# A change to a kernel

A Trainium2 kernel in Tile for eight cores. Each change is traced through the code before it is run; then its result is given, and at the end why.

## The inputs

From the reference program:

~~~python
kernel_name = 'mk_rec_standalone_d1_rec_r8_cb001e'
_drawn_inputs = setup_float32
def setup_float32(seed: int=0):
    np.random.seed(seed)
    _w = jnp.asarray
    def _rec_inputs():
        import jax
        import jax.numpy as jnp
        _rk = jax.random.key(0)
        r_inputs = -0.000849101 + 1.0004 * jax.random.normal(jax.random.fold_in(_rk, 1), (512, 39, 16), jnp.float32)
        return r_inputs
    r_inputs = _rec_inputs()
    def _L0_rec_setup():
        import jax, jax.numpy as jnp
        import numpy as np
        B, F0, D = (256, 39, 16)
        LAYER_SIZES = [128, 128, 128]
        key = jax.random.key(0)
        ks = jax.random.split(key, 1 + 2 * len(LAYER_SIZES))
        inputs = jax.random.normal(ks[0], (B, F0, D), dtype=jnp.float32)
        out = {'inputs': inputs}
        field_nums = [F0]
        for i, size in enumerate(LAYER_SIZES):
            fk = field_nums[-1]
            fan_in = F0 * fk
            scale = np.sqrt(2.0 / (fan_in + size)).astype(np.float32)
            out[f'w{i}'] = jax.random.normal(ks[1 + 2 * i], (F0, fk, size), dtype=jnp.float32) * scale
            out[f'b{i}'] = jnp.zeros((size,), dtype=jnp.float32)
            field_nums.append(size // 2)
        return out
    _L0_rec_all = _L0_rec_setup()
    _L0_rec_in = {k: v for k, v in _L0_rec_all.items() if k in ('w0', 'w1', 'w2', 'b0', 'b1', 'b2')}
    del _L0_rec_all
    return {'r_inputs': r_inputs, 'L0_rec_w0': _L0_rec_in['w0'], 'L0_rec_w1': _L0_rec_in['w1'], 'L0_rec_w2': _L0_rec_in['w2'], 'L0_rec_b0': _L0_rec_in['b0'], 'L0_rec_b1': _L0_rec_in['b1'], 'L0_rec_b2': _L0_rec_in['b2']}
def setup_float32(seed=0):
    import zlib
    import numpy as np
    out = dict(_drawn_inputs(seed))
    spreads = {'L0_rec_b0': (0.0, 0.1), 'L0_rec_b1': (0.0, 0.1), 'L0_rec_b2': (0.0, 0.1)}
    factors = {}
    for name, (base, spread) in spreads.items():
        noise = np.random.default_rng([zlib.crc32(name.encode()), seed]).standard_normal(out[name].shape)
        drawn = base * np.exp(spread * noise) if base else spread * noise
        out[name] = jnp.asarray(drawn.astype(out[name].dtype))
    for name, factor in factors.items():
        out[name] = (out[name] * factor).astype(out[name].dtype)
    return out
def setup_inputs():
    return {k: jnp.asarray(v).astype(jnp.bfloat16) for k, v in setup_float32(0).items()}
~~~

## The kernel

This version passes the check below.

~~~python
import concourse.bass as bass
import ml_dtypes
import numpy as np
from concourse import mybir
BF = mybir.dt.bfloat16
F32 = mybir.dt.float32
ALU = mybir.AluOpType
ACTF = mybir.ActivationFunctionType
AX = mybir.AxisListType
EQ = ALU.is_equal
BLOC = 64
NC = 4
NB = BLOC // NC
N = NB * 16
H = BLOC // 2
FIELDS = [list(range(a, a + 15, 2)) for a in (0, 1, 16, 17)] + [list(range(31, 39))]
XA, XB, XP, GG = 0, 2, 7, 9
def input_shard_spec():
    return {"r_inputs": (("core_a", "core_b", "hbm"), None, None)}
def tables():
    tab = np.zeros((49, 11, 128), np.float32)
    spare = [(i, list(range(i, 7))[a:a + 2]) for i in range(7) for a in range(0, 7 - i, 2)]
    for kl in range(16):
        i, js = spare[kl]
        for h8 in range(8):
            p = 8 * kl + h8
            for g in range(2):
                tab[2 * kl + g, XA + g, p] = 1
                if h8:
                    tab[2 * kl + g, XP + g, p] = 1
                elif g < len(js):
                    j = js[g]
                    tab[32 + j, XP + g, p] = 1
                    tab[7 * i + j, GG + g, p] = 1
                    tab[7 * j + i, GG + g, p] = 1
            for t in range(5):
                tab[FIELDS[t][h8] if t < 4 or h8 else 32 + i, XB + t, p] = 1
    return tab.astype(ml_dtypes.bfloat16)
def kernel(tc, ins, outs):
    nc = tc.nc
    x, out = ins["r_inputs"], outs[0]
    w0, w1, w2 = ins["L0_rec_w0"], ins["L0_rec_w1"], ins["L0_rec_w2"]
    bs = [ins["L0_rec_b0"], ins["L0_rec_b1"], ins["L0_rec_b2"]]
    tab_d = nc.inline_tensor(tables())
    with tc.sbuf_pool(name="c", bufs=1) as cp, tc.sbuf_pool(name="zp", bufs=12) as zp, \
            tc.tile_pool(name="dr", bufs=1, space=bass.MemoryType.DRAM) as dr, \
            tc.tile_pool(name="pz", bufs=2, space=bass.MemoryType.PSUM) as pz, \
            tc.tile_pool(name="pb", bufs=4, space=bass.MemoryType.PSUM) as pb, \
            tc.tile_pool(name="ps", bufs=1, space=bass.MemoryType.PSUM) as ps, \
            tc.manual_schedule():
        x0 = cp.tile([39, BLOC, 16], BF, name="x0")
        tab = cp.tile([49, 11, 128], BF, name="tab")
        xs = dr.tile([39, H * 16], BF, name="xs")
        w0s = cp.tile([128, 5, 2, 128], BF, name="w0s")
        wT = cp.tile([128, 4, 128], BF, name="wT")
        w0c = cp.tile([49, 128], BF, name="w0c")
        w4 = cp.tile([128, 2, 128], BF, name="w4")
        bb = cp.tile([128, 3], BF, name="bb")
        bias = cp.tile([128, 3], F32, name="bias")
        wl = [cp.tile([128, 5, 4, 128], BF, name=f"wl{i}") for i in range(2)]
        xb = cp.tile([128, 2, 5, 2 * N], BF, name="xb")
        xa = cp.tile([128, 2, 2, 2 * N], BF, name="xa")
        xp = cp.tile([128, 2, 2, 2 * N], BF, name="xp")
        r = [cp.tile([128, BLOC, 16], BF, name=f"r{i}") for i in range(3)]
        xk = [cp.tile([128, 4, BLOC * 16], BF, name=f"xk{i}") for i in range(2)]
        S = [cp.tile([128, BLOC], BF, name=f"S{i}") for i in range(3)]
        one = cp.tile([128, 1], BF, name="one")
        warm = cp.tile([128, 512], BF, name="warm")
        ident = cp.tile([128, 128], BF, name="ident")
        idm = cp.tile([128, 16, 8], BF, name="idm")
        mask = cp.tile([128, 1], F32, name="mask")
        pre = cp.tile([1, 1], BF, name="pre")
        x0f = x0[:].rearrange("p b d -> p (b d)")
        idmf = idm[:].rearrange("p k h -> p (k h)")
        def cols(c):
            return slice(c * N, (c + 1) * N)
        def at(tile, s, c):
            return tile[:, c // 2, s, (c % 2) * N:(c % 2 + 1) * N]
        def fields(w, t):
            f = FIELDS[t]
            return w[f[0]:f[-1] + 1:f[1] - f[0]]
        def ldx(eng, lo, hi):
            eng.dma_start(out=x0[:, lo:hi], in_=x[lo:hi].rearrange("b h d -> h b d"))
        def ldw0(eng, t):
            if t in (1, 3):
                eng.dma_start(out=w0s[:, t, 1], in_=fields(w0, t)[:, 1:32:2, :].rearrange("h k s -> k h s"))
            else:
                eng.dma_start(out=w0s[:, t].rearrange("p g s -> p (g s)"),
                              in_=fields(w0, t)[:, 0:32, :].rearrange("h (k g) s -> k h (g s)", g=2))
        def ldwT(eng, i):
            if i < 2:
                eng.dma_start(out=wT[:, i], in_=w0[1:32:2, 16 * i:16 * i + 15:2, :])
            else:
                eng.dma_start(out=wT[:, i], in_=w0[i - 2:32:2, 31:39, :])
        def ldw(eng, i, t):
            eng.dma_start(out=wl[i][:, t].rearrange("p g s -> p (g s)"),
                          in_=fields((w1, w2)[i], t).rearrange("h (k g) s -> k h (g s)", g=4))
        nc.vector.memset(one[:], 1.0)
        nc.vector.memset(warm[:], 0.0)
        ldx(nc.sync, 0, NB)
        nc.sync.dma_start(out=tab[:], in_=tab_d[:])
        nc.sync.dma_start(out=xs[:].rearrange("h (b d) -> h b d", d=16), in_=x[H:].rearrange("b h d -> h b d"))
        ldx(nc.sync, NB, H)
        for t in range(4):
            ldw0(nc.sync, t)
        nc.gpsimd.affine_select(out=ident[:], in_=one[:].to_broadcast([128, 128]), pattern=[[-1, 128]], base=0,
                                channel_multiplier=1, compare_op=EQ, fill=0.0)
        ldwT(nc.gpsimd, 0)
        ldwT(nc.gpsimd, 1)
        nc.gpsimd.tensor_copy(idm[:], ident[:].rearrange("p (k h) -> p k h", h=8))
        nc.gpsimd.memset(idm[:, :, 0], 0.0)
        ldw0(nc.gpsimd, 4)
        ldwT(nc.gpsimd, 2)
        ldwT(nc.gpsimd, 3)
        nc.gpsimd.dma_start(out=w0c[:], in_=w0[32:39, 32:39, :])
        for i in range(3):
            nc.gpsimd.dma_start(out=bb[:, i:i + 1], in_=bs[i][:].rearrange("(s o) -> s o", o=1))
        nc.vector.memset(S[0][0:64], 0.0)
        nc.vector.memset(S[1][0:64], 0.0)
        nc.scalar.activation(pre[:], one[0:1, :], ACTF.Relu)
        pw = ps.tile([128, 512], F32, name="s")
        for _ in range(4):
            nc.tensor.matmul(pw[:], warm[:, 0:128], warm[:], start=True, stop=True)
        def rep(us, q, dst, copy):
            w = q.stop - q.start
            p = pb.tile([128, 512], F32, name="pb")
            for i, u in enumerate(us):
                nc.tensor.matmul(p[:, i * w:(i + 1) * w], tab[0:39, u], x0f[:, q], start=True, stop=True)
            copy(dst, p[:, 0:len(us) * w] if len(us) == 1 else p[:].rearrange("p (u n) -> p u n", u=len(us)))
        act, dve = nc.scalar.copy, nc.vector.tensor_copy
        def rep_xa(c, copy):
            rep((XA, XA + 1), cols(c), at(xa, slice(0, 2), c), copy)
        def rep_xb(c, t, copy):
            rep((XB + t, XB + t + 2), cols(c), at(xb, slice(t, t + 3, 2), c), copy)
        def rep_xp(c, copy):
            rep((XP, XP + 1), cols(c), at(xp, slice(0, 2), c), copy)
        def rep_x4(c, copy):
            rep((XB + 4,), cols(c), at(xb, 4, c), copy)
        def mult(eng, dst, a, b):
            eng.tensor_tensor(dst, a, b, op=ALU.mult)
        def prod0(c, part, eng):
            if part == 0:
                zt = zp.tile([128, 2, 2, N], BF, name="zt")
                mult(eng, zt[:], at(xb, slice(0, 3, 2), c).unsqueeze(2).to_broadcast([128, 2, 2, N]),
                     at(xa, slice(0, 2), c).unsqueeze(1).to_broadcast([128, 2, 2, N]))
                return [(w0s[:, 2 * i, g], zt[:, i, g]) for i in range(2) for g in range(2)]
            zt = zp.tile([128, 2, N], BF, name="zs")
            if part == 1:
                mult(eng, zt[:], at(xb, slice(1, 4, 2), c), at(xa, slice(1, 2), c).to_broadcast([128, 2, N]))
                return [(w0s[:, 2 * i + 1, 1], zt[:, i]) for i in range(2)]
            mult(eng, zt[:], at(xb, slice(4, 5), c).to_broadcast([128, 2, N]), at(xp, slice(0, 2), c))
            return [(w4[:, g], zt[:, g]) for g in range(2)]
        def prod(li, c, t, eng):
            q = cols(c)
            zt = zp.tile([128, 4, N], BF, name="zt")
            mult(eng, zt[:], at(xb, slice(t, t + 1), c).to_broadcast([128, 4, N]), xk[li - 1][:, :, q])
            return [(wl[li - 1][:, t, g], zt[:, g]) for g in range(4)]
        def mm(z, pairs, first=False, last=False):
            for i, (w, m) in enumerate(pairs):
                nc.tensor.matmul(z[:], w, m, start=first and i == 0, stop=last and i == len(pairs) - 1)
        def relu(z, li, c):
            nc.scalar.activation(r[li][:, c * NB:(c + 1) * NB].rearrange("p b d -> p (b d)"), z[:], ACTF.Relu, bias=bias[:, li:li + 1])
        def spread(li, c, engs):
            rf = r[li][:].rearrange("p b d -> p (b d)")
            for g in range(4):
                engs[g].dma_start(out=xk[li][:, g, cols(c)], in_=rf[g:64:4, cols(c)].unsqueeze(1).to_broadcast([16, 8, N]))
        def zero():
            return pz.tile([128, N], F32, name="z")
        def dsum(li, c):
            lo = 64 if li < 2 else 0
            with nc.allow_low_precision("f32 sum of 16, rounded once to the output type"):
                nc.vector.tensor_reduce(S[li][lo:128, c * NB:(c + 1) * NB], r[li][lo:128, c * NB:(c + 1) * NB], AX.X, ALU.add)
        def asum(li, b):
            nc.scalar.activation(r[li][64:128, b], r[li][64:128, b], ACTF.Relu, accum_out=S[li][64:128, b:b + 1])
        SP4 = [nc.sync] * 4
        rep_xa(0, dve)
        rep_xb(0, 0, act)
        rep_xb(0, 1, act)
        rep_xp(0, act)
        rep_x4(0, act)
        a0 = prod0(0, 0, nc.vector)
        nc.vector.tensor_tensor(w0s[:, 0:3:2, 1], w0s[:, 0:3:2, 1], wT[:, 0:2], op=ALU.add)
        a1 = prod0(0, 1, nc.vector)
        a2 = prod0(0, 2, nc.vector)
        rep_xa(1, dve)
        z0 = zero()
        mm(z0, a0, first=True)
        rep_xb(1, 0, act)
        mm(z0, a1)
        rep_xb(1, 1, act)
        p4 = ps.tile([128, 512], F32, name="s")
        nc.tensor.matmul(p4[:, 0:256], idmf, w0s[:, 4].rearrange("p g s -> p (g s)"), start=True, stop=False)
        nc.tensor.matmul(p4[:, 0:256], idmf, wT[:, 2:4].rearrange("p g s -> p (g s)"), start=False, stop=False)
        for g in range(2):
            nc.tensor.matmul(p4[:, 128 * g:128 * g + 128], tab[0:49, GG + g], w0c[:], start=False, stop=g == 1)
        act(w4[:].rearrange("p g s -> p (g s)"), p4[:, 0:256])
        nc.gpsimd.tensor_copy(bias[:], bb[:])
        mm(z0, a2, last=True)
        rep_xp(1, act)
        relu(z0, 0, 0)
        rep_x4(1, act)
        nc.sync.dma_start(out=xa[:, 1].rearrange("p g n -> p (g n)"), in_=xs[0:32].rearrange("(k g) n -> k (g n)", g=2).unsqueeze(1).to_broadcast([16, 8, 4 * N]))
        nc.sync.dma_start(out=x0f[:, 2 * N:], in_=xs[:])
        for a in range(2):
            nc.sync.dma_start(out=xb[:, 1, 2 * a:2 * a + 2].rearrange("p g n -> p (g n)"), in_=xs[16 * a:16 * a + 16].rearrange("(h q) n -> h (q n)", q=2).unsqueeze(0).to_broadcast([16, 8, 4 * N]))
        spread(0, 0, [nc.sync, nc.sync, nc.gpsimd, nc.gpsimd])
        for t in range(5):
            ldw((nc.sync, nc.gpsimd)[t % 2], 0, t)
        b0 = prod0(1, 0, nc.vector)
        b1 = prod0(1, 1, nc.vector)
        b2 = prod0(1, 2, nc.vector)
        z1 = zero()
        mm(z1, b0, first=True)
        mm(z1, b1)
        mm(z1, b2, last=True)
        relu(z1, 0, 1)
        spread(0, 1, SP4)
        h = slice(2 * N, 4 * N)
        for u, dst in ((XP, xp[:, 1, 0]), (XP + 1, xp[:, 1, 1]), (XB + 4, xb[:, 1, 4])):
            rep((u,), h, dst, act)
        with nc.allow_low_precision("0/1"):
            nc.vector.tensor_reduce(mask[:], idmf, AX.X, ALU.max)
        dsum(0, 0)
        for c in (2, 3):
            z = zero()
            a = prod0(c, 0, nc.vector)
            b = prod0(c, 1, nc.vector)
            d = prod0(c, 2, nc.gpsimd)
            mm(z, a, first=True)
            mm(z, b)
            mm(z, d, last=True)
            relu(z, 0, c)
            spread(0, c, SP4)
        for i in range(2):
            if i:
                for t in range(5):
                    ldw(nc.sync, 1, t)
        sums = [(0, b) for b in range(16, 64)] + [(1, b) for b in range(0, 64)]
        done = 0
        mine = [cp.tile([BLOC, 128], BF, name=f"mine{i}") for i in range(3)]
        every = [cp.tile([BLOC, 8, 128], BF, name=f"every{i}") for i in range(3)]
        orow = out[:, :].rearrange("(r b) s -> b r s", r=8)
        def send(i, n, rows, c0):
            act(mine[i][0:n], tp[0:n, 0:128])
            with tc.collective(replica_groups=[list(range(8))], shared_outs=[every[i][0:n]], sems=1) as cc:
                (recv,) = cc.sems
                inc = cc.remote_dma_broadcast_einops(every[i][0:n], mine[i][0:n], remote_sem=recv, repeat="R p f -> S p R f")
                cc.wait_inc(recv, inc, acquire=[every[i][0:n]])
            nc.sync.dma_start(out=orow[rows, :, c0:c0 + 128], in_=every[i][0:n])
        for li in (1, 2):
            for c in range(NC):
                z = zero()
                ts = [0, 1, 2, 3, 4]
                ps_ = {}
                for t in ts:
                    if c == 0 and t == 4:
                        nc.vector.tensor_scalar(wl[li - 1][:, 4], wl[li - 1][:, 4], mask[:], None, op0=ALU.mult)
                    ps_[t] = prod(li, c, t, nc.gpsimd if t == 3 else nc.vector)
                order = [0, 1, 2, 4, 3]
                for n, t in enumerate(order):
                    mm(z, ps_[t], first=n == 0, last=n == 4)
                relu(z, li, c)
                if li == 1:
                    spread(1, c, SP4)
                    if c == 3:
                        dsum(0, 1)
                else:
                    dsum(2, c)
                if li == 1 and c < 3:
                    dsum(0, c + 1)
                if li == 2:
                    dsum(1, c)
                    if c == 3:
                        pass
        tp = ps.tile([128, 512], F32, name="s")
        for i in range(2):
            nc.tensor.matmul(tp[0:64, 64 * i:64 * i + 64], S[i][:], ident[:, 64:128], start=True, stop=True)
        send(0, 64, slice(0, 64), 0)
        tp = ps.tile([128, 512], F32, name="s")
        nc.tensor.matmul(tp[0:64, 0:128], S[2][:], ident[:], start=True, stop=True)
        send(2, 64, slice(0, 64), 128)
~~~

## The check

Each version is built for the chip and then run in the instruction-level simulator with its race detector on. The run must end, and the outputs must be finite and agree with the reference within bounds. A version can fail by a data race, a semaphore race, a deadlock, NaN or inf, wrong values, a read of memory that it has not written, or a refusal by the build. The simulator fills memory that was never written with NaN and refuses most reads of bytes that still belong to an earlier tile. Tile gives a tile its slot at its first write; tiles of one tag take their slots in the order in which the code first writes them, while other ready work may be reordered; a deadlock over slots is found when the kernel is built. The race detector takes semaphore waits and drains, with what follows from them, as order. Queue order serves between TensorE's matmuls and transposes, except in the row-tile case below; on another engine it does not order a compute instruction's write after an earlier compute instruction's read, whatever the distance. It also counts as data races, when nothing orders them, two engines on one PSUM bank and 32-partition quadrant, reads included; two matmuls from different row tiles of one tiling mode into one bank and quadrant; and two Pool instructions in which different Q7 cores both read or both write the same 16 partitions, the cores being counted from each operand's start partition. A wait on an engine's compute instruction covers its earlier compute instructions. Most reads of SBUF or PSUM bytes last written under another tensor's name are refused, padding included.

## Change 1, to the kernel above

~~~diff
--- before.py
+++ after.py
@@ -45,7 +45,7 @@
     with tc.sbuf_pool(name="c", bufs=1) as cp, tc.sbuf_pool(name="zp", bufs=12) as zp, \
             tc.tile_pool(name="dr", bufs=1, space=bass.MemoryType.DRAM) as dr, \
             tc.tile_pool(name="pz", bufs=2, space=bass.MemoryType.PSUM) as pz, \
-            tc.tile_pool(name="pb", bufs=4, space=bass.MemoryType.PSUM) as pb, \
+            tc.tile_pool(name="pb", bufs=5, space=bass.MemoryType.PSUM) as pb, \
             tc.tile_pool(name="ps", bufs=1, space=bass.MemoryType.PSUM) as ps, \
             tc.manual_schedule():
         x0 = cp.tile([39, BLOC, 16], BF, name="x0")
@@ -62,10 +62,9 @@
         xa = cp.tile([128, 2, 2, 2 * N], BF, name="xa")
         xp = cp.tile([128, 2, 2, 2 * N], BF, name="xp")
         r = [cp.tile([128, BLOC, 16], BF, name=f"r{i}") for i in range(3)]
-        xk = [cp.tile([128, 4, BLOC * 16], BF, name=f"xk{i}") for i in range(2)]
+        xk = [cp.tile([128, NC, 4, N], BF, name=f"xk{i}") for i in range(2)]
         S = [cp.tile([128, BLOC], BF, name=f"S{i}") for i in range(3)]
         one = cp.tile([128, 1], BF, name="one")
-        warm = cp.tile([128, 512], BF, name="warm")
         ident = cp.tile([128, 128], BF, name="ident")
         idm = cp.tile([128, 16, 8], BF, name="idm")
         mask = cp.tile([128, 1], F32, name="mask")
@@ -96,31 +95,33 @@
             eng.dma_start(out=wl[i][:, t].rearrange("p g s -> p (g s)"),
                           in_=fields((w1, w2)[i], t).rearrange("h (k g) s -> k h (g s)", g=4))
         nc.vector.memset(one[:], 1.0)
-        nc.vector.memset(warm[:], 0.0)
         ldx(nc.sync, 0, NB)
         nc.sync.dma_start(out=tab[:], in_=tab_d[:])
         nc.sync.dma_start(out=xs[:].rearrange("h (b d) -> h b d", d=16), in_=x[H:].rearrange("b h d -> h b d"))
         ldx(nc.sync, NB, H)
-        for t in range(4):
+        for t in (0, 2, 1, 3):
             ldw0(nc.sync, t)
-        nc.gpsimd.affine_select(out=ident[:], in_=one[:].to_broadcast([128, 128]), pattern=[[-1, 128]], base=0,
-                                channel_multiplier=1, compare_op=EQ, fill=0.0)
         ldwT(nc.gpsimd, 0)
         ldwT(nc.gpsimd, 1)
-        nc.gpsimd.tensor_copy(idm[:], ident[:].rearrange("p (k h) -> p k h", h=8))
-        nc.gpsimd.memset(idm[:, :, 0], 0.0)
         ldw0(nc.gpsimd, 4)
         ldwT(nc.gpsimd, 2)
         ldwT(nc.gpsimd, 3)
+        def ldbias(i):
+            nc.gpsimd.dma_start(out=bb[:, i:i + 1], in_=bs[i][:].rearrange("(s o) -> s o", o=1))
         nc.gpsimd.dma_start(out=w0c[:], in_=w0[32:39, 32:39, :])
-        for i in range(3):
-            nc.gpsimd.dma_start(out=bb[:, i:i + 1], in_=bs[i][:].rearrange("(s o) -> s o", o=1))
+        ldbias(0)
+        nc.gpsimd.affine_select(out=ident[:], in_=one[:].to_broadcast([128, 128]), pattern=[[-1, 128]], base=0,
+                                channel_multiplier=1, compare_op=EQ, fill=0.0)
+        nc.gpsimd.tensor_copy(idm[:], ident[:].rearrange("p (k h) -> p k h", h=8))
+        nc.gpsimd.memset(idm[:, :, 0], 0.0)
         nc.vector.memset(S[0][0:64], 0.0)
         nc.vector.memset(S[1][0:64], 0.0)
         nc.scalar.activation(pre[:], one[0:1, :], ACTF.Relu)
-        pw = ps.tile([128, 512], F32, name="s")
-        for _ in range(4):
-            nc.tensor.matmul(pw[:], warm[:, 0:128], warm[:], start=True, stop=True)
+        def busy(n):
+            pw = ps.tile([128, 512], F32, name="s")
+            for _ in range(n):
+                nc.tensor.matmul(pw[:], one[:].to_broadcast([128, 128]), one[:].to_broadcast([128, 512]), start=True, stop=True)
+        busy(6)
         def rep(us, q, dst, copy):
             w = q.stop - q.start
             p = pb.tile([128, 512], F32, name="pb")
@@ -153,7 +154,7 @@
         def prod(li, c, t, eng):
             q = cols(c)
             zt = zp.tile([128, 4, N], BF, name="zt")
-            mult(eng, zt[:], at(xb, slice(t, t + 1), c).to_broadcast([128, 4, N]), xk[li - 1][:, :, q])
+            mult(eng, zt[:], at(xb, slice(t, t + 1), c).to_broadcast([128, 4, N]), xk[li - 1][:, c])
             return [(wl[li - 1][:, t, g], zt[:, g]) for g in range(4)]
         def mm(z, pairs, first=False, last=False):
             for i, (w, m) in enumerate(pairs):
@@ -163,7 +164,14 @@
         def spread(li, c, engs):
             rf = r[li][:].rearrange("p b d -> p (b d)")
             for g in range(4):
-                engs[g].dma_start(out=xk[li][:, g, cols(c)], in_=rf[g:64:4, cols(c)].unsqueeze(1).to_broadcast([16, 8, N]))
+                engs[g].dma_start(out=xk[li][:, c, g], in_=rf[g:64:4, cols(c)].unsqueeze(1).to_broadcast([16, 8, N]))
+        def spread_out(li, c):
+            scr = dr.tile([64, N], BF, name=f"scr{li}{c}")
+            nc.scalar.dma_start(out=scr[:], in_=r[li][0:64, c * NB:(c + 1) * NB].rearrange("p b d -> p (b d)"))
+            return scr
+        def spread_in(li, c, scr):
+            nc.sync.dma_start(out=xk[li][:, c].rearrange("p g n -> p (g n)"),
+                              in_=scr[:].rearrange("(k g) n -> k (g n)", g=4).unsqueeze(1).to_broadcast([16, 8, 4 * N]))
         def zero():
             return pz.tile([128, N], F32, name="z")
         def dsum(li, c):
@@ -171,8 +179,8 @@
             with nc.allow_low_precision("f32 sum of 16, rounded once to the output type"):
                 nc.vector.tensor_reduce(S[li][lo:128, c * NB:(c + 1) * NB], r[li][lo:128, c * NB:(c + 1) * NB], AX.X, ALU.add)
         def asum(li, b):
-            nc.scalar.activation(r[li][64:128, b], r[li][64:128, b], ACTF.Relu, accum_out=S[li][64:128, b:b + 1])
-        SP4 = [nc.sync] * 4
+            with nc.allow_low_precision("f32 sum of 16, rounded once to the output type"):
+                nc.scalar.activation(r[li][64:128, b], r[li][64:128, b], ACTF.Relu, accum_out=S[li][64:128, b:b + 1])
         rep_xa(0, dve)
         rep_xb(0, 0, act)
         rep_xb(0, 1, act)
@@ -183,9 +191,9 @@
         a1 = prod0(0, 1, nc.vector)
         a2 = prod0(0, 2, nc.vector)
         rep_xa(1, dve)
+        rep_xb(1, 0, act)
         z0 = zero()
         mm(z0, a0, first=True)
-        rep_xb(1, 0, act)
         mm(z0, a1)
         rep_xb(1, 1, act)
         p4 = ps.tile([128, 512], F32, name="s")
@@ -194,30 +202,33 @@
         for g in range(2):
             nc.tensor.matmul(p4[:, 128 * g:128 * g + 128], tab[0:49, GG + g], w0c[:], start=False, stop=g == 1)
         act(w4[:].rearrange("p g s -> p (g s)"), p4[:, 0:256])
-        nc.gpsimd.tensor_copy(bias[:], bb[:])
+        nc.gpsimd.tensor_copy(bias[:, 0:1], bb[:, 0:1])
         mm(z0, a2, last=True)
+        relu(z0, 0, 0)
         rep_xp(1, act)
-        relu(z0, 0, 0)
         rep_x4(1, act)
         nc.sync.dma_start(out=xa[:, 1].rearrange("p g n -> p (g n)"), in_=xs[0:32].rearrange("(k g) n -> k (g n)", g=2).unsqueeze(1).to_broadcast([16, 8, 4 * N]))
         nc.sync.dma_start(out=x0f[:, 2 * N:], in_=xs[:])
         for a in range(2):
             nc.sync.dma_start(out=xb[:, 1, 2 * a:2 * a + 2].rearrange("p g n -> p (g n)"), in_=xs[16 * a:16 * a + 16].rearrange("(h q) n -> h (q n)", q=2).unsqueeze(0).to_broadcast([16, 8, 4 * N]))
         spread(0, 0, [nc.sync, nc.sync, nc.gpsimd, nc.gpsimd])
+        ldbias(1)
+        ldbias(2)
         for t in range(5):
-            ldw((nc.sync, nc.gpsimd)[t % 2], 0, t)
+            ldw((nc.sync, nc.gpsimd)[t > 2], 0, t)
         b0 = prod0(1, 0, nc.vector)
         b1 = prod0(1, 1, nc.vector)
         b2 = prod0(1, 2, nc.vector)
         z1 = zero()
         mm(z1, b0, first=True)
         mm(z1, b1)
-        mm(z1, b2, last=True)
-        relu(z1, 0, 1)
-        spread(0, 1, SP4)
         h = slice(2 * N, 4 * N)
         for u, dst in ((XP, xp[:, 1, 0]), (XP + 1, xp[:, 1, 1]), (XB + 4, xb[:, 1, 4])):
             rep((u,), h, dst, act)
+        mm(z1, b2, last=True)
+        relu(z1, 0, 1)
+        scr = spread_out(0, 1)
+        spread_in(0, 1, scr)
         with nc.allow_low_precision("0/1"):
             nc.vector.tensor_reduce(mask[:], idmf, AX.X, ALU.max)
         dsum(0, 0)
@@ -230,52 +241,56 @@
             mm(z, b)
             mm(z, d, last=True)
             relu(z, 0, c)
-            spread(0, c, SP4)
-        for i in range(2):
-            if i:
-                for t in range(5):
-                    ldw(nc.sync, 1, t)
-        sums = [(0, b) for b in range(16, 64)] + [(1, b) for b in range(0, 64)]
-        done = 0
+            scr = spread_out(0, c)
+            spread_in(0, c, scr)
+        nc.gpsimd.tensor_copy(bias[:, 1:3], bb[:, 1:3])
+        for t in range(5):
+            ldw(nc.sync, 1, t)
+        sums = [(0, b) for b in range(16, 64)] + [(1, b) for b in range(16)]
         mine = [cp.tile([BLOC, 128], BF, name=f"mine{i}") for i in range(3)]
         every = [cp.tile([BLOC, 8, 128], BF, name=f"every{i}") for i in range(3)]
         orow = out[:, :].rearrange("(r b) s -> b r s", r=8)
-        def send(i, n, rows, c0):
+        def send(i, tp, b0, n, c0):
             act(mine[i][0:n], tp[0:n, 0:128])
             with tc.collective(replica_groups=[list(range(8))], shared_outs=[every[i][0:n]], sems=1) as cc:
                 (recv,) = cc.sems
                 inc = cc.remote_dma_broadcast_einops(every[i][0:n], mine[i][0:n], remote_sem=recv, repeat="R p f -> S p R f")
                 cc.wait_inc(recv, inc, acquire=[every[i][0:n]])
-            nc.sync.dma_start(out=orow[rows, :, c0:c0 + 128], in_=every[i][0:n])
-        for li in (1, 2):
-            for c in range(NC):
-                z = zero()
-                ts = [0, 1, 2, 3, 4]
-                ps_ = {}
-                for t in ts:
-                    if c == 0 and t == 4:
-                        nc.vector.tensor_scalar(wl[li - 1][:, 4], wl[li - 1][:, 4], mask[:], None, op0=ALU.mult)
-                    ps_[t] = prod(li, c, t, nc.gpsimd if t == 3 else nc.vector)
-                order = [0, 1, 2, 4, 3]
-                for n, t in enumerate(order):
-                    mm(z, ps_[t], first=n == 0, last=n == 4)
-                relu(z, li, c)
-                if li == 1:
-                    spread(1, c, SP4)
-                    if c == 3:
-                        dsum(0, 1)
-                else:
-                    dsum(2, c)
-                if li == 1 and c < 3:
-                    dsum(0, c + 1)
-                if li == 2:
-                    dsum(1, c)
-                    if c == 3:
-                        pass
+            nc.sync.dma_start(out=orow[b0:b0 + n, :, c0:c0 + 128], in_=every[i][0:n])
+        def flip(li, b0, n, tp, c0):
+            lo = 64 if li < 2 else 0
+            nc.tensor.matmul(tp[0:n, c0:c0 + 128 - lo], S[li][:, b0:b0 + n], ident[:, lo:128], start=True, stop=True)
+        seq = [(li, c) for li in (1, 2) for c in range(NC)]
+        for n, (li, c) in enumerate(seq):
+            z = zero()
+            pr = {}
+            for t in range(5):
+                if c == 0 and t == 4:
+                    nc.vector.tensor_scalar(wl[li - 1][:, 4], wl[li - 1][:, 4], mask[:], None, op0=ALU.mult)
+                pr[t] = prod(li, c, t, nc.gpsimd if t == 3 else nc.vector)
+            for i, t in enumerate((0, 1, 2, 4, 3)):
+                mm(z, pr[t], first=i == 0, last=i == 4)
+                if n == 7 and i == 1:
+                    tp = ps.tile([128, 512], F32, name="s")
+                    flip(0, 0, 64, tp, 0)
+                    flip(1, 0, 64, tp, 64)
+                    send(0, tp, 0, 64, 0)
+                if n == 7 and i == 3:
+                    tp = ps.tile([128, 512], F32, name="s")
+                    flip(2, 0, 48, tp, 0)
+                    send(1, tp, 0, 48, 128)
+            if n:
+                pl, pc = seq[n - 1]
+                if (pl, pc) != (1, 0):
+                    dsum(pl, pc)
+            relu(z, li, c)
+            if li == 1:
+                scr = spread_out(1, c)
+                spread_in(1, c, scr)
+            for _ in range(10):
+                if sums:
+                    asum(*sums.pop(0))
+        dsum(2, 3)
         tp = ps.tile([128, 512], F32, name="s")
-        for i in range(2):
-            nc.tensor.matmul(tp[0:64, 64 * i:64 * i + 64], S[i][:], ident[:, 64:128], start=True, stop=True)
-        send(0, 64, slice(0, 64), 0)
-        tp = ps.tile([128, 512], F32, name="s")
-        nc.tensor.matmul(tp[0:64, 0:128], S[2][:], ident[:], start=True, stop=True)
-        send(2, 64, slice(0, 64), 128)
+        flip(2, 48, 16, tp, 0)
+        send(2, tp, 48, 16, 128)
~~~

### Trace

1. The diff, in order.
 - `pb` goes from `bufs=4` to 5 PSUM slots.
 - `xk` becomes `[128, NC, 4, N]`; `warm` is removed.
 - w0 load order becomes (0,2,1,3); `affine_select`, `idm` and its memset move after the Pool loads; `ldbias(i)` splits the bias loads.
 - `busy(6)` runs matmuls on broadcasts of `one` into tag "s".
 - `prod` and `spread` index `xk[...][:, c]`; new `spread_out`/`spread_in` pass through DRAM tiles `scr{li}{c}`.
 - `asum` gains a low-precision permit and is now called.
 - `z0`, `relu(z0)` and the three `h` reps change places; the bias copy is split in two; `ldw` queues change.
 - `send` takes `tp, b0, n, c0`; `flip` is new; the main loop runs over `seq` with flips and sends inside trip 7, `dsum` one trip late, and ten `asum` a trip.

2. PSUM space. Banks: `pz` 2, `pb` 5, `ps` 1, total 8. The Trainium skill gives 8 banks of 2 KiB per partition. Each tile is at most 512 fp32, one bank. It fits exactly. SBUF: `warm` loses 1 KiB per partition and `xk` keeps 4*1024 elements; no growth there.

3. `busy`. `nc.vector.memset(one[:], 1.0)` writes `one` [128,1] before the matmuls; the operands are step-0 views, 128 columns for the stationary and 512 for the moving. Output is one whole bank, and nobody reads it. Every matmul has `start=True`. `p4` then takes the single "s" slot after the release. PE is both writers' engine, so queue order serves. Closed by the memset of `one`.

4. `xk` layout. Old: `[:, g, cols(c)]`; new: `[:, c, g]`, N=256 elements. `prod` multiplies `at(xb, slice(t,t+1), c)` broadcast to [128,4,256] by `xk[li-1][:, c]`, also [128,4,256]. Writers: c=0, li=0 by `spread`; c=1..3 of li=0 and all c of li=1 by `spread_in`. In `spread`, partition p=8k+h of group g gets row 4k+g. In `spread_in`, `"(k g) n -> k (g n)"` with g=4 puts row 4k+g in group g for each of 8 copies. The maps agree, and match `ldw`'s `(k g)`.

5. The DRAM pass. `spread_out` writes all of `scr` [64,256] from `r[li][0:64, c*16:(c+1)*16]`; `spread_in` reads it on another queue. The skill says two DMAs are not ordered by a queue, only by the completion semaphore; Tile derives that from the write and read of the same `scr` tile. Names differ per (li,c), and `bufs=1` reuses nothing here. Destination is [128, 1024] against source [16,8,1024], one value per element. Closed by `scr` being one tracked tile.

6. Bias. `relu(z,0,c)` needs column 0: `ldbias(0)` then `bias[:, 0:1]`, before `relu(z0, 0, 0)`. Layers 1 and 2 need columns 1 and 2: `ldbias(1)`, `ldbias(2)`, then `bias[:, 1:3]` before the main loop. All columns are written before use.

7. Does the moved early PE work stall in a cycle? `z0` now follows `rep_xb(1,0)`; the slots of `pb` are freed by copies already queued on Act or Vector. For `z1`, the three `h` reps precede `mm(z1, b2)`; `b2` needs `xp` chunk 1, from `rep_xp(1, act)` emitted earlier. The `h` reps need `x0f[:, 2N:]`, whose DMA waits on `xs` and the earlier readers and writers. No operation among them waits for a later PE instruction.

8. `ident`, `idm` on Pool. `affine_select`, `tensor_copy` and the `idm[:, :, 0]` memset run on partitions 0..127 each, so a core touches its own 16 partitions. `idm` is read by `p4`, later. Closed.

9. `asum`. `sums` holds (0,16..63), 48 entries, then (1,0..15), 16 entries: 64. Ten a trip: trips 0..5 take 60, trip 6 takes 4. Entries of layer 1 begin at index 48, in trip 4; `relu(z,1,0)` ran in trip 0. `asum` writes partitions 64:128 of `r`, while `spread_out` reads 0:64. ReLU of a ReLU output changes nothing. Layer 0 chunk 0 has `dsum(0, 0)`, layer 1 chunk 0 has `asum`, matching the `(pl, pc) != (1, 0)` skip. The permit covers the bf16 accumulator output.

10. `dsum` schedule, by hand, after the `mm` loop of trip n with `seq[n-1]`:
 - n=1: (1,0), skipped. n=2: (1,1). n=3: (1,2). n=4: (1,3).
 - n=5: (2,0), S[2] columns 0:16. n=6: (2,1), columns 16:32.
 - n=7: (2,2), columns 32:48. After the loop: `dsum(2, 3)`, columns 48:64.

11. First flips, n=7, i=1: `flip(0, 0, 64, tp, 0)` and `flip(1, 0, 64, tp, 64)`. S[0] and S[1] partitions 0:64 are zeroed by memsets; partitions 64:128 are complete by trips 6 and 4. Output tp[0:64, 0:64] and [0:64, 64:128], with `ident[:, 64:128]`. The second `start=True` clears bits, not data, and neither group accumulates further. Sound.

12. Second flip, n=7, i=3: is S[2] written through column 47? The line is `flip(2, 0, 48, tp, 0)`, reading `S[2][:, 0:48]`. It stands inside `for i, t in enumerate(...)`. The `dsum(pl, pc)` with (2,2) stands after that loop in the same trip. At the flip, S[2] has only columns 0:32 (trips 5 and 6). Columns 32:48 have no writer: the memsets cover only `S[0][0:64]` and `S[1][0:64]`.

13. Can Tile put `dsum(2, 2)` first? The dependency comes from the traced order: the flip is a read preceding the write, so the write must wait for the read. The miss is therefore certain on every schedule. S[2] is its own name in a `bufs=1` pool, with a slot since `dsum(2, 0)`; those bytes belong to no earlier tile, so they carry the simulator's NaN fill.

14. What follows. The matmul's stationary operand holds NaN in columns 32:48, so tp rows 32:48, all 128 columns, become NaN. `act(mine[1][0:48], ...)` copies it, the broadcast sends it, and output rows 32:48 per core, columns 128:256, are NaN. `send(2, tp, 48, 16, 128)` writes only rows 48:64 and never repairs them.

15. Remaining places. Is there a slot cycle over "s" in trip 7? The second `tp` waits for the first `act` into `mine[0]`, which waits for the first flips; earlier Act work is trip 6's. No cycle. Pool's `prod` for t=3 is issued before the sends, so a collective wait does not hold the loop's last matmuls. `every[i][0:n]` is written and read over the same n rows.

16. Weighing. No build refusal, race or cycle was found ahead of the flip. The fault is a one-trip lag: `dsum` was delayed by a trip, and the flip in trip 7 needs the chunk summed later in that trip. It reads fresh bytes of its own tile, so the report should be NaN rather than a refusal over another tile's data; a report as an unwritten read is the next likeliest form. Forecast: NaN on the way through `mine[1]` to the output.

Verdict before the run: it produces NaN or inf (chance of passing: 3 in 100).

### Result

The version read memory that it had not written, or went out of bounds.

~~~text
concourse.bass_interp.WorkerFailure: Worker process crashed during simulation: 1 (exit code 1), 2 (exit code 1), 3 (exit code 1), 4 (exit code 1), 5 (exit code 1), 6 (exit code 1), 7 (exit code 1), 8 (exit code 1)
Worker 1 raised RuntimeError: Attempt to read data for sbuf tensor S2_135 (id: 26) accessed memory that's partially uninitialized
(The other workers' errors are in this exception's `raised`, and on stderr.)
~~~

## Trying a fix

Step 12 found this fault. The message's S2_135 is the tile S[2]; "partially uninitialized" fits columns 32:48 of the flip's read 0:48. The repair must trace dsum(2, 2) before that flip, so the dsum block moves ahead of the matmul loop.

~~~diff
--- before.py
+++ after.py
@@ -269,4 +269,8 @@
                     nc.vector.tensor_scalar(wl[li - 1][:, 4], wl[li - 1][:, 4], mask[:], None, op0=ALU.mult)
                 pr[t] = prod(li, c, t, nc.gpsimd if t == 3 else nc.vector)
+            if n:
+                pl, pc = seq[n - 1]
+                if (pl, pc) != (1, 0):
+                    dsum(pl, pc)
             for i, t in enumerate((0, 1, 2, 4, 3)):
                 mm(z, pr[t], first=i == 0, last=i == 4)
@@ -280,8 +284,4 @@
                     flip(2, 0, 48, tp, 0)
                     send(1, tp, 0, 48, 128)
-            if n:
-                pl, pc = seq[n - 1]
-                if (pl, pc) != (1, 0):
-                    dsum(pl, pc)
             relu(z, li, c)
             if li == 1:
~~~

Before the flip in trip 7, S[2] now has columns 0:48 from trips 5, 6 and 7. Vector's own order is unchanged, since the matmul loop issues no Vector work, and dsum(2, 2) waits only for trip 6's relu, so no cycle arises. No tile or slot is added. The partial sends of 48 and 16 rows and the asum results could still hide a second fault, but none is seen. Chance of passing: 88 in 100.

The patched version passed the check.

The pass confirms that, with `dsum(2, 2)` traced before the flip, no read of unwritten `S[2]` remains; the patched version was not run on a chip. The patch cures the fault, adds no wait beyond the true dependency and keeps Vector's order. "The repair must trace dsum(2, 2) before that flip" is too strong: flipping and sending `0:32` in the loop and `32:64` at the end would also supply the missing sums.

## Why change 1 failed

The check's rule decides the case: a plain matmul's read of SBUF bytes that the run has not written is refused. Before the change, each `dsum(2, c)` ran in its own trip and the transpose of `S[2]` followed the whole loop. After it, `flip(2, 0, 48, tp, 0)` in trip 7 is traced before `dsum(2, 2)`, so columns 32:48 of `S[2]` are unwritten when it reads them.

A chip would be harmed too (not run). The code transposes those 16 columns and broadcasts them into output rows 32:48 of each core's block, and the last send covers only rows 48:64.

The trace in hindsight. Steps 10, 12 and 13 reached the true cause, but the form of the failure was forecast wrongly.

Step 16 is false in "the report should be NaN", and so is the verdict: the read was refused. The step had ranked an unwritten read next.

Step 14 is false as an event in "`act(mine[1][0:48], ...)` copies it, the broadcast sends it": the run stopped at the read.

Step 11 has the two trips the wrong way round in "complete by trips 6 and 4" for `S[0]` and `S[1]`. The 48 layer-0 sums end at index 47, in trip 4. `S[1]` ends with the 64th sum, in trip 6. Both still precede trip 7.

The patched version's pass shows no further fault in the check, in the places of step 15 included.

To carry over. When a reduction is delayed by a trip and a transpose of its result is moved into the loop, list which columns have been summed at the exact traced position of the read, not by the end of that trip. In this run the simulator refused the read of SBUF columns never written, before any NaN could spread.
